# A change to a kernel

A Trainium2 kernel in raw Bass. Each change is traced through the code before it is run; then its result is given, and at the end why.

## The inputs

The reference program's inputs, by name, type and shape:

~~~text
x: float32 [8, 192, 48, 48]
L0_conv_in_proj_w: float32 [768, 192]
L0_conv_conv_w: float32 [384, 1, 3, 3]
L0_conv_conv_b: float32 [384]
L0_conv_x_proj_w: float32 [4, 44, 384]
L0_conv_dt_w: float32 [4, 384, 12]
L0_conv_dt_b: float32 [4, 384]
L0_conv_A_logs: float32 [1536, 16]
L0_conv_Ds: float32 [1536]
L0_conv_ln_w: float32 [384]
L0_conv_ln_b: float32 [384]
L0_conv_out_proj_w: float32 [192, 384]
L1_conv_w_qkv: float32 [576, 192]
L1_conv_b_qkv: float32 [576]
L1_conv_w_dw: float32 [576, 1, 3, 3]
L1_conv_b_dw: float32 [576]
L1_conv_w_proj: float32 [192, 192]
L1_conv_b_proj: float32 [192]
L1_conv_temperature: float32 [4, 1, 1]
~~~

## The kernel

This version passes the check below. Parts that the changes do not touch are left out, as marked.

~~~python
from contextlib import ExitStack
import numpy as np
import concourse.bass as bass
from concourse import mybir
F32 = mybir.dt.float32
BF16 = mybir.dt.bfloat16
ALU = mybir.AluOpType
ACT = mybir.ActivationFunctionType
ds = bass.ds
NB, C, H, W = 8, 192, 48, 48
L = H * W
CP = 96
CT = C // CP
DI = 384
J = DI // 128
K, N, R = 4, 16, 12
CH = 8 * W
NC = L // CH
# ... lines 19 to 23 left out
MT = L // 128
# ... lines 25 to 28 left out
U = 0
DTS = U + 2 * J * L
# ... lines 31 to 37 left out
DEL, DU, DBU, HB = (XS + i * JC for i in (0, 2, 4, 8))
SCAN_END = HB + NH * JC
STG = Y
HT = SCAN_END
CT_T = HT + JC
POOL_N = (0, 3, 6, 9)
TURN_N = (1, 4, 7, 10, 13)
DVE_N = tuple(i for i in range(N) if i not in POOL_N + TURN_N)
NP, ND, NT = len(POOL_N), len(DVE_N), 3 * len(TURN_N)
SUM_AT = {0: 3, 2: 4, 3: 6, 5: 7, 6: 9, 8: 10, 9: 12, 11: 13, 12: 14, 14: 16, 15: 17}
SUM_ORDER = tuple(sorted(SUM_AT, key=SUM_AT.get))
NS = len(SUM_ORDER)
ADD_AT = {5: 0, 8: 1, 11: 2}
DELTA_AT = {1: 0, 4: 1, 7: 2}
X_AT = {2: 0, 5: 1, 8: 2}
SOFT = ((3, "abs", 0), (4, "exp", 0), (5, "ln", 0), (6, "abs", 1), (7, "exp", 1), (8, "ln", 1),
        (9, "abs", 2), (10, "exp", 2), (11, "ln", 2))
SOFT_N = {(op, j): n + 1 for n, (i, op, j) in enumerate(SOFT)}
LN_AT = {i: j for i, op, j in SOFT if op == "ln"}
GM = 6
Z = 0
SQ = J * L
PADS = PAD + 4
V = 0
XP2 = V + PAIRS * L
XN1 = XP2 + 3 * PADS
AREA = SCAN_END + 2 * JC
X = AREA - CT * L
VT = X - MT * PAIRS * 128
KZ = VT - PAIRS * L
Q = KZ - PAIRS * L
PB = Q - 4 * QC
XPAD = J * L
XF = XPAD + PADS + 8
KS = XN1 + CT * L
SUMS = KS + 10 * MT
WQ = SUMS + 128
WPR = WQ + CT * QT * 128
XPAD2 = WPR + PAIRS * C + 4
# ... lines 77 to 82 stand in the diff
def build(nc, t, out):
    ctx = ExitStack()
    with ctx:
        def sb(name, shape, dt=F32):
            return ctx.enter_context(nc.sbuf_tensor(name, shape, dt))
        def sem(name):
            return ctx.enter_context(nc.semaphore(name))
        w_in = sb("w_in", [CP, CT, 2 * DI])
        w_xp = sb("w_xp", [128, J, 2, 128])
        w_dt = sb("w_dt", [128, K, DI])
        ident = sb("ident", [128, 128])
        a_neg = sb("a_neg", [128, J, K, N])
        d_skip = sb("d_skip", [128, J, K])
        d_sum = sb("d_sum", [128, J, 2])
        d_diag = sb("d_diag", [128, J, 128])
        w_cv = sb("w_cv", [128, J, 9])
        b_cv = sb("b_cv", [128, J])
        b_dt = sb("b_dt", [128, J, K])
        ln_w = sb("ln_w", [128, J])
        ln_b = sb("ln_b", [128, J])
        w_out = sb("w_out", [128, J, C])
        gmat = sb("gmat", [CP, CP])
        mean_m = sb("mean_m", [128, 128])
        b_qkv = sb("b_qkv", [128, QT])
        w_dw = sb("w_dw", [128, QT, 9])
        b_dw = sb("b_dw", [128, QT])
        b_pr = sb("b_pr", [CP, CT])
        t_q = sb("t_q", [128, PAIRS])
        t_all = sb("t_all", [128, HEADS])
        t_neg = sb("t_neg", [128, HEADS])
        hones = sb("hones", [128, 128])
        hind = sb("hind", [128, 2])
        ssel = sb("ssel", [128, 2])
        eps5 = sb("eps5", [128, 1])
        ntiny = sb("ntiny", [128, 1])
        stiny = sb("stiny", [128, 1])
        ones = sb("ones", [128, 1])
        ln_shift = sb("ln_shift", [128, 1])
        zeros = sb("zeros", [128, J])
# ... lines 122 to 139 left out
        ps = ctx.enter_context(nc.psum_tensor("ps", [128, 8, 512], F32))
        def ar(off, n, p0=0, p1=128):
            return area[p0:p1, off:off + n]
        u_v = ar(U, 2 * J * L).rearrange("p (o j l) -> p o j l", o=2, j=J)
        dts = ar(DTS, L)
        row_b = ar(ROWB, 2 * ROWS * CH).rearrange("p (s r l) -> p s r l", s=2, r=ROWS)
        row_c = ar(ROWC, 2 * ROWS * CH).rearrange("p (s r l) -> p s r l", s=2, r=ROWS)
        stage = ar(STG, 2 * L, 0, 4 * N).rearrange("p (o l) -> p o l", o=2)
# ... lines 148 to 153 left out
        c_t = ar(CT_T, 2 * MT * 32).rearrange("p (t n) -> p t n", n=32)
# ... lines 155 to 167 left out
        vt = ar(VT, PAIRS * MT * 128).rearrange("p (i m c) -> p i m c", i=PAIRS, m=MT)
        xp2 = [ar(XP2 + i * PADS, PAD).rearrange("p (h w) -> p h w", h=HP) for i in range(3)]
        kr = ar(KS, 2 * MT)
        kn = ar(KS + 2 * MT, PAIRS * 2 * MT).rearrange("p (i m) -> p i m", i=PAIRS)
        ksc = ar(KS + 6 * MT, PAIRS * 2 * MT).rearrange("p (i m) -> p i m", i=PAIRS)
# ... lines 173 to 202 left out
        xp_mm = sem("xp_mm")
        xp_ev = sem("xp_ev")
        xp_dv = sem("xp_dv")
# ... lines 206 to 209 left out
        da = sem("da")
        scan = sem("scan")
# ... lines 212 to 216 left out
        ct_mm = sem("ct_mm")
        ct_cp = sem("ct_cp")
# ... lines 219 to 225 left out
        dp_v = sem("dp_v")
# ... lines 227 to 260 left out
        loads = [
            (w_in[:], t["w_in"]), (w_xp[:], t["w_xp"]), (w_dt[:], t["w_dt"]),
# ... lines 263 to 265 left out
            (b_qkv[:], t["b_qkv"]), (w_dw[:], t["w_dw"]), (b_dw[:], t["b_dw"]),
            (b_pr[:], t["b_pr"]), (t_q[:], t["t_q"]), (t_all[:], t["t_all"]), (hones[:], t["hones"]),
            (hind[:], t["hind"]), (ssel[:], t["ssel"]),
        ]
        block = ctx.enter_context(nc.Block())
        def alone(e):
            e.sem_inc(passed, 1)
        def barrier(e, b, i):
            alone(e)
            e.drain().then_inc(phase, 1)
            e.wait_ge(phase, b * 8 + 4 * (i + 1))
        def wait_stored(e, b):
            e.wait_ge(stored, b * 16 + 16)
        def wait_conv(e, b, j):
            e.wait_ge(conv, b * 54 + (18 * j + 18))
        def wait_cv2(e, b, i):
            e.wait_ge(cv2, b * 108 + (18 * i + 18))
        def snap(e, v):
            return v if isinstance(v, int) else e.snap(v)
        def conv_taps(e, base, i, done, src, dst, w, bias):
            base = snap(e, base + 18 * i)
            acc = dst.rearrange("p (h w) -> p h w", h=H)
            for tap in range(9):
                dy, dx = divmod(tap, 3)
                for half in range(2):
                    r = H // 2 * half
                    a, x = acc[:, r:r + H // 2], src[:, r + dy:r + dy + H // 2, dx:dx + W]
                    if tap == 0:
                        e.tensor_scalar(a, x, w[:, i, 0:1], bias[:, i:i + 1], ALU.mult, ALU.add).then_inc(done, 1)
                    else:
                        e.wait_ge(done, base + (2 * tap - 1 + half))
                        e.scalar_tensor_tensor(out=a, in0=x, scalar=w[:, i, tap:tap + 1], in1=a,
                                               op0=ALU.mult, op1=ALU.add).then_inc(done, 1)
        def conv_qkv(e, b, i):
            p, kind = divmod(i, 3)
            e.wait_ge(qk_ev, b * 36 + (6 * i + 6 + 2))
            conv_taps(e, b * 108, i, cv2, xp2[i % 3], (v_v[:, p], q_v[:, p], kz[:, p])[kind], w_dw, b_dw)
        def copy_vt(e, b, p, g):
            n = (min(4 * g + 4, MT) - 4 * g) * 128
# ... lines 305 to 310 stand in the diff
            return u_v[:, 1, j].rearrange("p (w h) -> p w h", w=W), u_v[:, 0, j].rearrange("p (h w) -> p w h", h=H)
        def walk(e, body):
            order = [(k, c) for k in range(K) for c in range(NC)]
            for i, (k, c) in enumerate(order):
                body(k, c, c % 2, order[i - 1] if i else None, order[i + 1] if i + 1 < len(order) else None)
        def pos(k, c):
            return c * CH if k < 2 else (NC - 1) * CH - c * CH
        def rev(ap, k):
            return ap if k < 2 else ap[:, ::-1]
        def turn_at(m):
            for t, n in enumerate(TURN_N):
                if n + 1 <= m <= n + 3:
                    return n, 3 * t + m - n - 1, m - n - 1
            return None
        def ct_group(q):
            return q // 3, 8 * (q % 3), (8, 8, 2)[q % 3], (0, 1, 4, 5, 6, 7)[q]
        def y_chunk(k, c):
            if k % 2 == 0:
                return y_v[:, :, ds(pos(k, c), CH)]
            return y_v.rearrange("p j (h w) -> p j w h", h=H)[:, :, ds(c * 8 if k < 2 else (NC - 1) * 8 - c * 8, 8), :]
        def y_psum(k):
            p = ps[:, 5:8, 0:CH]
            return p if k % 2 == 0 else p.rearrange("p j (w h) -> p j w h", w=8)
        @block.sync
        def _(e):
            for dst, src in loads:
                e.dma_start(dst, src).then_inc(consts, 16)
            e.dma_start(xf, t["x"][0:1].rearrange("o (t p) l -> p (o t) l", p=CP)).then_inc(x_in, 16)
            def row_group(g, k, c, q, first, dst, landed):
                alone(e)
                e.dma_start(dst[:, q % 2], rows[k % 2:k % 2 + 1, 2 * N * (k // 2) + first + ROWS * q:
                                               2 * N * (k // 2) + first + ROWS * (q + 1), ds(pos(k, c), CH)]
                            .broadcast_to([128, ROWS, CH])).then_inc(landed[q % 2], 16)
            def b_group(g, k, c, q):
                e.wait_ge(dbus, g * 16 + (ROWS * q + ROWS))
                row_group(g, k, c, q, 0, row_b, b_in)
            def c_group(g, k, c, q):
                before = ROWS * ((q + 2) % 4) + ROWS
                e.wait_ge(hcp, g * NP + (NP * (q // 2) + sum(n < before for n in POOL_N)))
                alone(e)
                e.wait_ge(c_ps, g * ND + (ND * (q // 2) + sum(n < before for n in DVE_N)))
                row_group(g, k, c, q, N, row_c, c_in)
            def store_x(b, k, c):
                dst = xi_d[ds(b + 1, 1), k:k + 1].rearrange("o j p l -> p (o j l)")
                e.wait_ge(unit_ev, b * 2 * UC + c * 2 + (2 * NC * k + 1))
                alone(e)
# ... lines 357 to 359 left out
            def store_z(b, k, c):
                e.wait_ge(unit_ev, b * 2 * UC + c * 2 + (2 * NC * k + 2))
                alone(e)
                e.dma_start(z_d[ds(b + 1, 1), k:k + 1].rearrange("o j p l -> p (o j l)")[:, ds(c * CH, CH)], z_st[:])\
                    .then_inc(z_out, 16)
            def load_x(b, k, c):
                e.wait_ge(unit_mm, b * 2 * UC + c * 2 + (2 * NC * k + 2))
                alone(e)
                e.dma_start(xz[:], xn_d[ds(b + 1, 1)].rearrange("o p t l -> p (o t) l")[:, :, ds(c * CH, CH)])\
                    .then_inc(xz_in, 16)
            def scan_rows(b):
                e.wait_ge(xn_out, b * 16 + 16)
                alone(e)
                e.wait_ge(xp_dv, b * 12 + 3)
                alone(e)
                e.dma_start(rows[0][:, 0:CH], stage[:, 0, 0:CH]).then_inc(rows_out[0], 16)
                e.wait_ge(rows_out[0], b * 32 + 16)
                alone(e)
                b_group(e.snap(b * 24), 0, 0, 0)
                e.wait_ge(xp_dv, b * 12 + 8)
                alone(e)
                e.dma_start(rows[0][:, CH:L], stage[:, 0, CH:L]).then_inc(rows_out[0], 16)
                def body(k, c, par, last, nxt):
                    g = e.snap(b * 24 + (c + k * NC))
                    for q in range(4):
                        if q == 1 and last and last[0] < UK:
                            store_x(b, *last)
                            store_z(b, *last)
                        if q == 1 and k < UK:
                            load_x(b, k, c)
                        if q == 1 and k == UK and last[0] < UK:
                            e.wait_ge(dp_u, b * 24 + UC)
                            alone(e)
                            e.wait_ge(z_out, b * 16 * UC + 16)
                            alone(e)
# ... lines 395 to 397 left out
                        elif nxt:
                            if not last:
                                e.wait_ge(rows_out[0], b * 32 + 32)
                                alone(e)
                            if nxt[0] != k and nxt[0] == 1:
                                e.wait_ge(rows_out[1], b * 16 + 16)
                                alone(e)
                            b_group(g + 1, *nxt, 0)
                        c_group(g, k, c, q)
                        if q == 0 and not last:
                            e.wait_ge(xp_dv, b * 12 + 14)
                            alone(e)
                            e.dma_start(rows[1], stage[:, 1]).then_inc(rows_out[1], 16)
                walk(e, body)
            def image(b, nxt):
# ... lines 413 to 420 left out
                alone(e)
                e.dma_start(xn_d[ds(b + 2, 1)].rearrange("o p t l -> p (o t) l"), xf).then_inc(xn_out, 16)
                e.wait_ge(xi_out, b * 16 * UC + 16 * UC + 16)
                alone(e)
                e.wait_ge(n_mm, b * 14 + 14)
                alone(e)
                e.wait_ge(xi_top, 16)
                for j in range(J):
                    if j == 2:
                        e.wait_ge(conv, b * 54 + (54 + 18))
                        alone(e)
# ... lines 432 to 443 left out
            with e.Fori(0, NB - 2) as b:
                image(b, b + 2)
                alone(e)
            for b in range(NB - 2, NB):
                image(b, NB - 1)
                alone(e)
            e.wait_ge(stored, (NB + 1) * 16)
        @block.tensor
        def _(e):
            e.wait_ge(consts, 16 * len(loads))
            e.wait_ge(prepared, 13)
            def group_sum(n, step):
                e.wait_ge(gn_v, n * GN_OPS + (14 + 4 * step))
                e.matmul(ps[0:CP, 5, 8 * step:8 * step + CT], gmat[:], (gq[:], gmv[:, :, 0])[step == 0],
                         start=True, stop=True).then_inc(gn_p, 1)
            group_sum(0, 0)
            group_sum(0, 1)
            e.wait_ge(gn_v, GN_OPS)
            for j in range(J):
                if j:
                    e.wait_ge(in_ev, 3 * j)
                for q in range(3):
                    for s in range(2):
                        for k in range(CT):
                            m = e.matmul(ps[:, 2 * q + s, 0:CH], w_in[:, k, j * 128:(j + 1) * 128],
                                         xf[:, k, (2 * q + s) * CH:(2 * q + s + 1) * CH], start=k == 0, stop=k == CT - 1)
                    m.then_inc(in_mm, 1)
            e.wait_ge(in_ev, 9)
            for j in range(J):
                for c in range(NC):
                    e.wait_ge(z_ge, 6 * j + c + 1)
                    for k in range(CT):
                        m = e.matmul(ps[:, c, 0:CH], w_in[:, k, DI + j * 128:DI + (j + 1) * 128],
                                     xf[:, k, c * CH:(c + 1) * CH], start=k == 0, stop=k == CT - 1)
                    m.then_inc(z_mm, 1)
            e.wait_ge(z_ge, 24)
            group_sum(1, 0)
            group_sum(1, 1)
            e.wait_ge(gn_v, 2 * GN_OPS)
            def front(b):
                def x_proj(o, c):
                    if c == 0:
                        e.wait_ge(gel if o == 0 else uwh, b * 3 + 3)
# ... lines 487 to 494 stand in the diff
                    e.wait_ge(xp_ev, b * 12 + (6 * o + 8))
                    e.wait_ge(xp_dv, b * 12 + (6 * o + 8))
                    if o == 1:
                        e.wait_ge(dp_v, b * 72 + 3)
                    alone(e)
                    for q in range(3 * o, 3 * o + 3):
                        _, t0, n, bank = ct_group(q)
                        for i in range(n):
                            t = t0 + i
                            m = e.matmul(ps[:, bank, 64 * i:64 * i + 64], stage[:, o, t * 128:(t + 1) * 128],
                                         ident[0:4 * N, 0:4 * N], is_transpose=True)
                        m.then_inc(ct_mm, 1)
                for c in range(NC):
                    x_proj(0, c)
                    if c == 1:
                        e.wait_ge(xp_ev, b * 12 + 3)
                        e.wait_ge(x2s, b * 12 + 4)
                        for j in range(J):
                            e.matmul(ps[:, 5 + j, 0:CH], w_dt[64:128, 0, j * 128:(j + 1) * 128], dts[64:128, 0:CH],
                                     start=True, stop=True).then_inc(dp_mm, 1)
                for c in range(NC):
                    x_proj(1, c)
                    if c == 1:
                        turn_c(0)
                turn_c(1)
            def scan_phase(b):
# ... lines 521 to 527 stand in the diff
                        e.wait_ge(scan, g * 48 + (3 + 3 * n + 3))
                    e.wait_ge(turn_cp, g * NT + (NT + at))
                    for j in range(J):
                        i = e.matmul(ps[:, 0, j * 128:(j + 1) * 128], hb[:, n % NH, j, tt * 128:(tt + 1) * 128],
                                     ident[:], is_transpose=True)
                    i.then_inc(turn_mm, 1)
                def turned_sum(g, m):
                    n, at, tt = turn_at(m)
                    e.wait_ge(turn_cp, g * NT + (NT + at + 1))
                    for j in range(J):
                        i = e.matmul(ps[:, 5 + j, tt * 128:(tt + 1) * 128], ht[:, tt, j * 128:(j + 1) * 128], ident[:],
                                     start=False, stop=False)
                    i.then_inc(turn_sum, 1)
                def state_sum(g, i):
                    if i in POOL_N:
                        e.wait_ge(hcp, g * NP + (NP + POOL_N.index(i) + 1))
                    else:
                        e.wait_ge(hcs, g * ND + (1 + DVE_N.index(i) + 1))
                    for j in range(J):
                        if i == 0:
                            e.wait_ge(yev, g * 3 + (j + 1))
                        m = e.matmul(ps[:, 5 + j, 0:CH], ident[:], hb[:, i % NH, j], start=i == 0, stop=i == N - 1)
                    m.then_inc(ysum, 1)
                def slot(g, m):
                    for i in SUM_ORDER:
                        if SUM_AT[i] == m and i in POOL_N:
                            state_sum(g, i)
                    if turn_at(m):
                        turn(g, m)
                    if turn_at(m - 1):
                        turned_sum(g, m - 1)
                    for i in SUM_ORDER:
                        if SUM_AT[i] == m and i in DVE_N:
                            state_sum(g, i)
                def unit(k, h, gd, i):
                    e.wait_ge(hcs, gd + (1 + DVE_N.index((8, 12)[i]) + 1))
                    e.wait_ge(xz_in, h * 16 + 16)
                    for t in range(CT):
                        at = i * DI + k * 128
                        m = e.matmul(ps[:, 1, 0:CH], w_in[:, t, at:at + 128], xz[:, t], start=t == 0, stop=t == CT - 1)
                    m.then_inc(unit_mm, 1)
                def body(k, c, par, last, nxt):
                    g = e.snap(b * 24 + (c + k * NC))
                    gd = e.snap(g * ND)
                    h = e.snap(b * UC + (c + k * NC)) if k < UK else None
                    for m in range(N):
                        j = DELTA_AT.get(m) if nxt else None
                        if j is not None:
                            e.wait_ge(hcs, gd + (1, 2, 3)[j])
                            delta_tile(*nxt, j, 1)
                        if k < UK and m in UNIT_AT:
# ... lines 579 to 584 stand in the diff
                            if k == 0:
                                e.matmul(ps[:, 5 + j, 0:CH], d_diag[:, j], u_v[:, 0, j, ds(pos(k, c), CH)],
                                         start=False, stop=False)
                            else:
                                e.matmul(y_psum(k)[:, j], ident[:], y_chunk(k, c)[:, j], start=False, stop=False)
                walk(e, body)
                g = e.snap(b * 24 + 23)
                slot(g, N)
                slot(g, N + 1)
            def back(b):
                alone(e)
                with e.Fori(0, 3) as cc:
                    for s in range(2):
                        e.wait_ge(cen, b * 6 + cc * 2 + (s + 1))
                        for j in range(J):
                            m = e.matmul(ps[:, 6 + s, 0:CH], mean_m[:], y_v[:, j, ds(cc * 2 * CH + s * CH, CH)],
                                         start=j == 0, stop=j == J - 1)
                        m.then_inc(mu_mm, 1)
                def variance(c):
                    e.wait_ge(sqs, b * 6 + (c + 1))
                    e.wait_ge(nrm, b * 18 + (3 * c + 3))
                    for j in range(J):
                        m = e.matmul(ps[:, c % 2, 0:CH], mean_m[:], sq_v[:, j, c * CH:(c + 1) * CH],
                                     start=j == 0, stop=j == J - 1)
                    m.then_inc(var_mm, 1)
                def out_proj(c):
                    e.wait_ge(gate, b * 18 + (3 * c + 3))
                    for h in range(CT):
                        e.wait_ge(x1s, b * 12 + (2 * c + h + 1))
                        for j in range(J):
                            m = e.matmul(ps[0:CP, 2 + 2 * (c % 2) + h, 0:CH], w_out[:, j, h * CP:(h + 1) * CP],
                                         y_v[:, j, c * CH:(c + 1) * CH], start=j == 0, stop=j == J - 1)
                        m.then_inc(o_mm, 1)
                for c in range(NC):
                    variance(c)
                    if c >= 2:
                        out_proj(c - 2)
                out_proj(NC - 2)
                out_proj(NC - 1)
            def attention(b):
# ... lines 625 to 628 left out
                alone(e)
# ... lines 630 to 637 left out
                def transpose_v(p, g):
                    if g >= 2:
                        e.wait_ge(vt_ev, b * 10 + (5 * p + g - 1))
                    for m in range(4 * g, min(4 * g + 4, MT)):
# ... lines 642 to 651 left out
                def k_norms(p):
                    e.wait_ge(qsq, b * 4 + 2 * p + 2)
                    for m in range(MT):
# ... lines 655 to 662 left out
                for p in range(PAIRS):
# ... lines 664 to 700 left out
                    alone(e)
                    for c in range(3):
# ... lines 703 to 713 left out
                        def values(w):
# ... lines 715 to 718 left out
                            for s in range(2):
                                i = e.matmul(ps[64 * h:64 * h + 64, 6 + s, 0:CH], vt[:, p, m, 64 * h:64 * h + 64],
                                             pb[:, w % 4, s * CH:(s + 1) * CH], start=m == 0, stop=m == MT - 1)
                            i.then_inc(pv, 1)
                        scores(0)
                        for m in range(MT):
                            if m + 1 < MT:
# ... lines 726 to 749 left out
        def _(e):
# ... lines 751 to 767 left out
            for s, v in ((xp_dv, 2), (scan, 3), (hcs, 1), (yev, 3), (cen, 2), (x1s, 4), (x2s, 4), (nrm, 6), (stored, 16), (unit_mm, 2), (xi_out, 16),
# ... lines 769 to 773 left out
                    for i in range(6):
                        e.bn_stats(gst[:, k, i], x[:, k, i * CH:(i + 1) * CH]).then_inc(gn_v, 1)
            def groupnorm(n, q, x, xn):
                g = snap(e, n * GN_OPS)
                e.wait_ge(gn_v, g + 12)
                alone(e)
                for k in range(CT):
                    e.bn_aggr(gmv[:, k], gst[:, k].rearrange("p a c -> p (a c)")).then_inc(gn_v, 1)
                e.wait_ge(gn_v, g + 14)
                e.wait_ge(gn_p, n * 2 + 1)
                e.tensor_tensor(gdm[:], gmv[:, :, 0], ps[0:CP, 5, 0:CT], ALU.subtract).then_inc(gn_v, 1)
                e.tensor_copy(gmean[:], ps[0:CP, 5, 0:CT]).then_inc(gn_v, 1)
                e.wait_ge(gn_v, g + 16)
                e.tensor_tensor(gd2[:], gdm[:], gdm[:], ALU.mult).then_inc(gn_v, 1)
                e.wait_ge(gn_v, g + 17)
                e.tensor_tensor(gq[:], gd2[:], gmv[:, :, 1], ALU.add).then_inc(gn_v, 1)
                e.wait_ge(gn_a, n * 2 + 2)
                e.scalar_tensor_tensor(out=gnb[:, q], in0=gmean[:], scalar=-1.0, in1=grs[:, q],
                                       op0=ALU.mult, op1=ALU.mult).then_inc(gn_v, 1)
                e.wait_ge(gn_v, g + 19)
                for k in range(CT):
                    e.tensor_scalar(xn[:, k], x[:, k], grs[:, q, k:k + 1], gnb[:, q, k:k + 1],
                                    ALU.mult, ALU.add).then_inc(gn_v, 1)
            def conv_tiles(b, first=False):
                for j in range(J):
                    if first:
                        e.wait_ge(pad0, 3)
                        e.wait_ge(in_ev, 3 * j + 3)
                    else:
                        e.wait_ge(xi_in[j % 2], b * (16, 32)[j != 1] + (16 * (j // 2 + 1) - (16, 32)[j != 1]))
                    conv_taps(e, b * 54, j, conv, xpads[j % 2], u_v[:, 0, j], w_cv, b_cv)
            e.wait_ge(x_in, 16)
            channel_stats(xf)
            groupnorm(0, 0, xf, xf)
            conv_tiles(0, True)
            e.wait_ge(x_in, 32)
            channel_stats(xf)
            groupnorm(1, 0, xf, xf)
            def delta(g, par, j, bank=1):
# ... lines 813 to 851 stand in the diff
                    g16, g48, gd = e.snap(g * 16), e.snap(g * 48), e.snap(g * ND)
                    for i in range(N):
                        e.wait_ge(dbus, g16 + (8 + i + 1))
                        e.wait_ge(carry, g16 + (i + 13))
                        free, before = (i - NH) % N, i < NH
                        if free in TURN_N:
                            e.wait_ge(turn_mm, g * NT + ((NT, 0)[before] + 3 * TURN_N.index(free) + 3))
                        else:
                            e.wait_ge(ysum, g * NS + ((NS, 0)[before] + SUM_ORDER.index(free) + 1))
                        for j in range(J):
                            e.wait_ge(da, g48 + (3 * i + j + 1))
# ... lines 863 to 868 stand in the diff
                            times_c(g, i - 1)
                        if nxt and i in LN_AT:
                            delta(g + 1, 1 - par, LN_AT[i])
                def times_c(g, i):
                    if i not in DVE_N:
                        return
                    d = DVE_N.index(i)
                    e.wait_ge(scan, g * 48 + (3 + 3 * i + 3))
                    e.wait_ge(c_ps, g * ND + (ND + d + 1))
                    e.wait_ge(carry, g * 16 + (N + i + 1))
                    e.tensor_tensor(hb[:, i % NH], hb[:, i % NH], ps[:, 1:2, 0:CH].broadcast_to([128, J, CH]),
                                    ALU.mult).then_inc(hcs, 1)
                walk(e, body)
                times_c(e.snap(b * 24 + 23), N - 1)
            def back(b):
                alone(e)
                with e.Fori(0, 3) as cc:
                    for s in range(2):
                        o = y_v[:, :, ds(cc * 2 * CH + s * CH, CH)]
                        e.wait_ge(mu_mm, b * 6 + cc * 2 + (s + 1))
                        e.tensor_tensor(o, o, ps[:, 6 + s:7 + s, 0:CH].broadcast_to([128, J, CH]),
                                        ALU.subtract).then_inc(cen, 1)
                e.wait_ge(cen, b * 6 + 8)
                alone(e)
                def gated(c):
                    e.wait_ge(rsd, b * 12 + (2 * c + 2))
                    for j in range(J):
                        o = y_v[:, j, c * CH:(c + 1) * CH]
                        e.scalar_tensor_tensor(out=o, in0=o, scalar=ln_w[:, j:j + 1], in1=ps[:, c % 2, 0:CH],
                                               op0=ALU.mult, op1=ALU.mult).then_inc(nrm, 1)
                    e.wait_ge(z_ge, b * 3 + (24 + 3))
                    for j in range(J):
                        o = y_v[:, j, c * CH:(c + 1) * CH]
                        e.wait_ge(nrm, b * 18 + (6 + 3 * c + j + 1))
                        e.scalar_tensor_tensor(out=o, in0=o, scalar=ln_b[:, j:j + 1], in1=z_v[:, j, c * CH:(c + 1) * CH],
                                               op0=ALU.add, op1=ALU.mult).then_inc(gate, 1)
                def residual(c):
                    for h in range(CT):
                        xo = x_v[:, h, c * CH:(c + 1) * CH]
# ... lines 908 to 984 left out
        def _(e):
            e.wait_ge(consts, 16 * len(loads))
            e.activation(a_neg[:], a_neg[:], ACT.Exp).then_inc(exp_a, 1)
            for s, v in ((z_ge, 6), (qk_ev, 2), (ex, 3), (o_ev, 1), (xp_ev, 2), (c_ps, ND)):
                e.sem_inc(s, v)
            e.wait_ge(prepared, 13)
            def group_std(n, q):
                e.wait_ge(gn_p, n * 2 + 2)
                e.activation(glog[:], ps[0:CP, 5, 8:8 + CT], ACT.Ln, bias=eps5[0:CP]).then_inc(gn_a, 1)
                e.wait_ge(gn_a, n * 2 + 1)
                e.activation(grs[:, q], glog[:], ACT.Exp, scale=-0.5).then_inc(gn_a, 1)
            def pad_tile(j):
                for q in range(3):
                    e.wait_ge(in_mm, j * 3 + (q + 1))
                    e.activation(xpads[j % 2][:, 16 * q + 1:16 * q + 17, 1:1 + W].rearrange("p (a h) w -> p a h w", a=2),
                                 ps[:, 2 * q:2 * q + 2, 0:CH].rearrange("p a (h w) -> p a h w", w=W),
                                 ACT.Copy).then_inc(in_ev, 1)
            e.preload_act_table_set("natural_log_exp_and_others")
            group_std(0, 0)
            for j in range(J):
                if j == 2:
                    wait_conv(e, 0, 0)
                pad_tile(j)
            for j in range(J):
                for c in range(NC):
                    e.wait_ge(z_mm, 6 * j + c + 1)
                    e.activation(z_first[:, j, c * CH:(c + 1) * CH], ps[:, c, 0:CH], ACT.Copy).then_inc(z_ge, 1)
            group_std(1, 0)
            def softplus(g, par, k, op, j, bank=1, h=None):
                x, y = dlt[:, par, j], du[:, par, j]
                if op == "x":
                    e.wait_ge(dp_mm, g * 3 + (j + 1))
                    e.activation(x, ps[:, bank, 0:CH], ACT.Identity, bias=b_dt[:, j, k:k + 1]).then_inc(dp_rd, 1)
                elif op == "abs":
                    e.wait_ge(dp_rd, g * 3 + (j + 1))
                    e.activation(y, x, ACT.Abs).then_inc(dp_a, 1)
                elif op == "exp":
                    e.wait_ge(dp_a, g * 9 + SOFT_N["abs", j])
                    e.activation(y, y, ACT.Exp, scale=-1.0).then_inc(dp_a, 1)
                else:
                    e.wait_ge(dp_a, g * 9 + SOFT_N["exp", j])
                    if bank == 1 and j < 2:
                        e.wait_ge(dp_rd, g * 3 + (j + 2))
                    if bank == 1 and j == 2:
                        e.wait_ge(hcs, g * ND + (1 + DVE_N.index(8) + 1 - ND))
# ... lines 1030 to 1040 stand in the diff
                    wait_conv(e, b, j)
                    e.activation(u_v[:, 0, j], u_v[:, 0, j], ACT.Gelu).then_inc(gel, 1)
                e.preload_act_table_set("natural_log_exp_and_others")
# ... lines 1044 to 1059 stand in the diff
                    e.activation(hst[:, i], src, ACT.Copy).then_inc(carry, 1)
                def c_copy(g, i, nxt, h=None):
                    if i not in DVE_N:
                        return
                    if nxt and i == 2:
                        e.wait_ge(dp_rd, g * 3 + (3 + 1))
                    if h is not None and i == 14:
                        e.wait_ge(unit_ev, h * 2 + 2)
                    if nxt and i in (5, 8, 11):
                        e.wait_ge(dp_v, g * 3 + (3 + (i - 2) // 3))
                    d = DVE_N.index(i)
                    q = i // ROWS
                    e.wait_ge(c_in[q % 2], g * 32 + (16 * (q // 2) + 16))
                    e.wait_ge(hcs, g * ND + (d + 1))
                    e.activation(ps[:, 1, 0:CH], row_c[:, q % 2, i % ROWS], ACT.Copy).then_inc(c_ps, 1)
                def turned_product(g, k, c, m):
                    n, at, tt = turn_at(m)
                    t = c * 3 if k < 2 else (NC - 1) * 3 - c * 3
                    e.wait_ge(turn_mm, g * NT + (NT + at + 1))
                    e.wait_ge(turn_sum, g * NT + (NT + at - 2))
                    e.activation(ht[:, tt], ps[:, 0, 0:CH], ACT.Copy,
                                 scale=c_t[:, ds(t + (k % 2 * MT + tt), 1), k // 2 * N + n]).then_inc(turn_cp, 1)
                def unit_out(h, i):
                    e.wait_ge(unit_mm, h * 2 + (2 + i + 1))
                    e.wait_ge(xi_out if i == 0 else z_out, h * 16 + 16)
                    if i == 0:
                        e.activation(x_st[:, 1:9, 1:1 + W], ps[:, 1, 0:CH].rearrange("p (h w) -> p h w", w=W),
                                     ACT.Copy).then_inc(unit_ev, 1)
                    else:
                        e.activation(z_st[:], ps[:, 1, 0:CH], ACT.Copy).then_inc(unit_ev, 1)
                def store_y(g, k, c, j):
# ... lines 1091 to 1098 stand in the diff
                    h = e.snap(b * UC + (c + k * NC)) if k < UK else None
                    e.wait_ge(dp_v, g * 3 + 3)
                    for i in range(N):
                        if nxt and i == 3:
                            e.wait_ge(dbus, g16 + 8)
                        for j in range(J):
# ... lines 1105 to 1110 stand in the diff
                                store_y(g - 1, *last, j + 1)
                            if j == 1 and i < 2 and last:
                                turned_product(g - 1, *last, N - 1 + i)
                            elif j == 1 and turn_at(i - 1):
                                turned_product(g, k, c, i - 1)
                        if i == 0 and last:
                            hold_state(*last, N - 1)
                            c_copy(g - 1, N - 1, None)
                        if i >= 1:
                            hold_state(k, c, i - 1)
                        if k < UK and i - 1 in UNIT_AT:
                            unit_out(h, UNIT_AT.index(i - 1))
                        if nxt and i in LN_AT:
                            softplus(g + 1, 1 - par, nxt[0], "ln", LN_AT[i], h=h if i == 11 else None)
                        if i >= 1:
                            c_copy(g, i - 1, nxt, h)
                        if i == 2 and last:
                            if k == 0:
                                e.wait_ge(rows_out[0], b * 32 + 32)
                                e.wait_ge(rows_out[1], b * 16 + 16)
                            store_y(g - 1, *last, 0)
                        if nxt:
                            for at, op, j in SOFT:
                                if at == i and op != "ln":
                                    softplus(g + 1, 1 - par, nxt[0], op, j)
                walk(e, body)
                e.wait_ge(scan, b * 1152 + (1152 + 3))
                hold_state(K - 1, NC - 1, N - 1)
                g = e.snap(b * 24 + 23)
                c_copy(g, N - 1, None)
                turned_product(g, K - 1, NC - 1, N - 1)
                turned_product(g, K - 1, NC - 1, N)
                for j in range(J):
                    store_y(g, K - 1, NC - 1, j)
            def back(b):
                alone(e)
                e.preload_act_table_set("gelu_and_others")
                e.wait_ge(z_in, b * 16 + 16)
                for j in range(J):
# ... lines 1150 to 1162 left out
            def attention(b):
                group_std(b * 2 + 2, 1)
                def pad_qkv(i):
                    if i >= 3:
                        wait_cv2(e, b, i - 3)
                    alone(e)
# ... lines 1169 to 1192 left out
                def k_norms(p):
                    e.wait_ge(n_mm, b * 14 + (7 * p + 7))
                    root(ps[:, 2, 0:2 * MT], kn[:, p], ksc[:, p], ksc[:, p], k_ac, b * 6 + 3 * p)
                for p in range(PAIRS):
# ... lines 1197 to 1224 left out
                    alone(e)
                    for c in range(3):
                        turn = e.snap(b * 6 + (c + 3 * p))
                        base = e.snap(turn * 36)
                        for w in range(2 * MT):
# ... lines 1230 to 1235 left out
                        e.wait_ge(pv, base + (2 * MT + 4))
                        e.activation(q_v[:, p, ds(c * QC, QC)].rearrange("p (s l) -> p s l", s=2),
                                     ps[:, 6:8, 0:CH], ACT.Copy).then_inc(o_ev, 1)
# ... lines 1239 to 1248 left out
        def _(e):
# ... lines 1250 to 1261 left out
            def front(b):
                e.wait_ge(xn_out, b * 16 + 16)
                alone(e)
                o, u = column_copy(e, b, 1)
                e.tensor_tensor(o, u, ones[:, 0:1, None].broadcast_to([128, W, H]), ALU.mult).then_inc(uwh, 1)
            def scan_phase(b):
                def delta_u(g, par, k, c):
                    e.wait_ge(dp_v, g * 3 + 3)
                    e.tensor_tensor(du[:, par], dlt[:, par], u_v[:, k % 2, :, ds(pos(k, c), CH)], ALU.mult)\
# ... lines 1271 to 1290 left out
                def body(k, c, par, last, nxt):
# ... lines 1292 to 1306 left out
            def back(b):
                alone(e)
            def attention(b):
                alone(e)
# ... lines 1311 to 1323 left out
def layouts(i):
# ... lines 1325 to 1335 left out
    w_xp = np.zeros((2, 128, DI), f)
    w_dt = np.zeros((K, 128, DI), f)
    for k in range(K):
        a = k // 2
        w_xp[k % 2, 32 * a:32 * a + 2 * N] = xp[k, R:]
        w_xp[k % 2, 64 + 32 * a:64 + 32 * a + R] = xp[k, :R]
# ... lines 1342 to 1358 left out
    return {
        "x": i["x"].reshape(NB, C, L),
        "w_in": np.moveaxis(i["L0_conv_in_proj_w"].T.reshape(CT, CP, 2 * DI), 0, 1),
        "w_xp": col(np.moveaxis(w_xp, 2, 0)),
# ... lines 1363 to 1390 left out
~~~

## The check

Each version is built for the chip and then run in the instruction-level simulator with its race detector on. The run must end, and the outputs must be finite and agree with the reference within bounds. A version can fail by a data race, a semaphore race, a deadlock, NaN or inf, wrong values, a read of memory that it has not written, or a refusal by the build. The simulator fills memory that was never written with NaN and refuses most reads of bytes that still belong to an earlier tile.

## Change 1, to the kernel above

~~~diff
--- before.py
+++ after.py
@@ -77,6 +77,8 @@
 UK = 3
 UC = UK * NC
 UNIT_AT = (10, 14)
+LATE_ROWS = {(0, 2): 2, (1, 0): 3, (1, 2): 4, (2, 0): 5}
+LATE_STAGE = {(0, 0): 3, (0, 2): 4, (1, 0): 5}
 assert WQ >= ROWB and XPAD2 + PADS <= Y
 assert XN1 + CT * L <= Q and XF + CT * L <= PB and STG + 2 * L <= XS
 assert XF >= XPAD + L and XPAD == XP2 + L
@@ -305,6 +307,8 @@
             e.wait_ge(vt_mm, b * 10 + (5 * p + g + 1))
             e.activation(vt[:, p, 4 * g:min(4 * g + 4, MT)],
                          ps[:, 3 + g % 2, 0:n].rearrange("p (m c) -> p m c", c=128), ACT.Copy).then_inc(vt_ev, 1)
+        def xp_bank(o, c):
+            return 6 + c % 2 if o == 1 and c >= 2 else 2 * o + c % 2
         def column_copy(e, b, j):
             wait_conv(e, b, J - 1)
             e.wait_ge(gel, b * 3 + (j + 1))
@@ -487,8 +491,11 @@
                     if o == 0 or c >= 2:
                         e.wait_ge(xp_ev, b * 12 + (6 * o + c + 1))
                         e.wait_ge(xp_dv, b * 12 + (6 * o + c + 1))
+                    if o == 1 and c == 2:
+                        alone(e)
+                        e.wait_ge(dp_v, b * 72 + 3)
                     for j in range(J):
-                        m = e.matmul(ps[:, 2 * o + c % 2, 0:CH], w_xp[:, j, o], u_v[:, o, j, c * CH:(c + 1) * CH],
+                        m = e.matmul(ps[:, xp_bank(o, c), 0:CH], w_xp[:, j, o], u_v[:, o, j, c * CH:(c + 1) * CH],
                                      start=j == 0, stop=j == J - 1)
                     m.then_inc(xp_mm, 1)
                 def turn_c(o):
@@ -521,7 +528,7 @@
                 def delta_tile(k, c, j, bank=0):
                     e.matmul(ps[:, bank, 0:CH], w_dt[:, k, j * 128:(j + 1) * 128], dts[:, ds(pos(k, c), CH)],
                              start=True, stop=True).then_inc(dp_mm, 1)
-                e.wait_ge(ct_cp, b * GM + GM)
+                e.wait_ge(ct_cp, b * GM + 3)
                 def turn(g, m):
                     n, at, tt = turn_at(m)
                     if tt == 0:
@@ -579,6 +586,9 @@
                             unit(k, h, gd, UNIT_AT.index(m))
                         if m < 2 and last:
                             slot(g - 1, N + m)
+                        if m == 3 and not last:
+                            alone(e)
+                            e.wait_ge(ct_cp, b * GM + GM)
                         slot(g, m)
                         if m in ADD_AT:
                             j = ADD_AT[m]
@@ -813,39 +823,37 @@
                 e.wait_ge(dp_a, g * 9 + SOFT_N["ln", j])
                 e.scalar_tensor_tensor(out=dlt[:, par, j], in0=dlt[:, par, j], scalar=0.0, in1=ps[:, bank, 0:CH],
                                        op0=ALU.max, op1=ALU.add).then_inc(dp_v, 1)
+            def stage_rows(b, o, c):
+                e.wait_ge(xp_mm, b * 12 + (6 * o + c + 1))
+                e.tensor_copy(stage[:, o, c * CH:(c + 1) * CH], ps[0:4 * N, xp_bank(o, c), 0:CH]).then_inc(xp_dv, 1)
+            def c_columns(b, q):
+                o, t0, n, bank = ct_group(q)
+                e.wait_ge(ct_mm, b * GM + (q + 1))
+                for a in range(2):
+                    m = e.tensor_copy(c_t[:, o * MT + t0:o * MT + t0 + n, N * a:N * a + N],
+                                      ps[:, bank, 0:64 * n].rearrange("p (t r) -> p t r", r=4 * N)
+                                      [:, :, 2 * N * a + N:2 * N * a + 2 * N])
+                m.then_inc(ct_cp, 1)
             def front(b):
                 def by_columns(j):
                     o, u = column_copy(e, b, j)
                     e.tensor_copy(o, u).then_inc(uwh, 1)
-                def stage_rows(o, c):
-                    e.wait_ge(xp_mm, b * 12 + (6 * o + c + 1))
-                    e.tensor_copy(stage[:, o, c * CH:(c + 1) * CH], ps[0:4 * N, 2 * o + c % 2, 0:CH]).then_inc(xp_dv, 1)
-                def c_columns(o):
-                    for q in range(3 * o, 3 * o + 3):
-                        _, t0, n, bank = ct_group(q)
-                        e.wait_ge(ct_mm, b * GM + (q + 1))
-                        for a in range(2):
-                            m = e.tensor_copy(c_t[:, o * MT + t0:o * MT + t0 + n, N * a:N * a + N],
-                                              ps[:, bank, 0:64 * n].rearrange("p (t r) -> p t r", r=4 * N)
-                                              [:, :, 2 * N * a + N:2 * N * a + 2 * N])
-                        m.then_inc(ct_cp, 1)
                 e.wait_ge(xn_out, b * 16 + 16)
                 alone(e)
                 by_columns(0)
-                stage_rows(0, 0)
+                stage_rows(b, 0, 0)
                 by_columns(2)
                 for c in range(1, NC):
-                    stage_rows(0, c)
+                    stage_rows(b, 0, c)
                 for j in range(J):
                     delta(e.snap(b * 24), 0, j, 5 + j)
-                stage_rows(1, 0)
-                stage_rows(1, 1)
+                stage_rows(b, 1, 0)
+                stage_rows(b, 1, 1)
                 wait_stored(e, b)
                 alone(e)
-                c_columns(0)
-                for c in range(2, NC):
-                    stage_rows(1, c)
-                c_columns(1)
+                for q in range(3):
+                    c_columns(b, q)
+                stage_rows(b, 1, 2)
             def scan_phase(b):
                 def body(k, c, par, last, nxt):
                     g = e.snap(b * 24 + (c + k * NC))
@@ -863,6 +871,10 @@
                             e.tensor_tensor_scan(rev(hb[:, i % NH, j], k), rev(ps[:, 2 + j, 0:CH], k),
                                                  rev(dbu[:, i % NH, j], k), hst[:, i, j:j + 1],
                                                  ALU.mult, ALU.add).then_inc(scan, 1)
+                            if not last and (i, j) in LATE_STAGE:
+                                stage_rows(b, 1, LATE_STAGE[i, j])
+                            if not last and i == 2:
+                                c_columns(b, 3 + j)
                         if i == 0 and last:
                             times_c(g - 1, N - 1)
                         if i >= 1:
@@ -1030,11 +1042,11 @@
                     if h is not None:
                         e.wait_ge(unit_ev, h * 2 + 1)
                     e.activation(ps[:, bank, 0:CH], y, ACT.Ln, bias=1.0).then_inc(dp_a, 1)
+            def dt_rows(b, o, c):
+                e.wait_ge(xp_mm, b * 12 + (6 * o + c + 1))
+                e.activation(dts[64 - 64 * o:128 - 64 * o, c * CH:(c + 1) * CH], ps[64:128, xp_bank(o, c), 0:CH],
+                             ACT.Copy).then_inc(xp_ev, 1)
             def front(b):
-                def dt_rows(o, c):
-                    e.wait_ge(xp_mm, b * 12 + (6 * o + c + 1))
-                    e.activation(dts[64 - 64 * o:128 - 64 * o, c * CH:(c + 1) * CH], ps[64:128, 2 * o + c % 2, 0:CH],
-                                 ACT.Copy).then_inc(xp_ev, 1)
                 alone(e)
                 e.preload_act_table_set("gelu_and_others")
                 for j in range(J):
@@ -1044,16 +1056,16 @@
                 g0 = e.snap(b * 24)
                 e.wait_ge(z_out, b * 16 * UC + 16)
                 e.wait_ge(xn_out, b * 16 + 16)
-                dt_rows(0, 0)
-                dt_rows(0, 1)
+                dt_rows(b, 0, 0)
+                dt_rows(b, 0, 1)
                 for j in range(J):
                     softplus(g0, 0, 0, "x", j, 5 + j)
                 for n, (_, op, j) in enumerate(SOFT):
                     if n % 2 == 0 and n < 8:
-                        dt_rows(0, 2 + n // 2)
+                        dt_rows(b, 0, 2 + n // 2)
                     softplus(g0, 0, 0, op, j, 5 + j)
-                for c in range(NC):
-                    dt_rows(1, c)
+                dt_rows(b, 1, 0)
+                dt_rows(b, 1, 1)
             def scan_phase(b):
                 def hold_state(k, c, i):
                     src = zeros[:] if isinstance(c, int) and c == NC - 1 else hb[:, i % NH, :, CH - 1 if k < 2 else 0]
@@ -1091,8 +1103,10 @@
                     e.wait_ge(ysum, g * NS + 2 * NS)
                     e.wait_ge(turn_sum, g * NT + 2 * NT)
                     e.activation(y_chunk(k, c)[:, j], y_psum(k)[:, j], ACT.Copy).then_inc(yev, 1)
-                e.wait_ge(xp_dv, b * 12 + 14)
-                e.wait_ge(ct_cp, b * GM + GM)
+                e.wait_ge(xp_dv, b * 12 + 10)
+                e.wait_ge(xp_ev, b * 12 + 10)
+                alone(e)
+                e.wait_ge(ct_cp, b * GM + 3)
                 def body(k, c, par, last, nxt):
                     g = e.snap(b * 24 + (c + k * NC))
                     g16, g48 = e.snap(g * 16), e.snap(g * 48)
@@ -1105,6 +1119,10 @@
                             e.wait_ge(scan, g48 + (3 * i + j + 1))
                             e.activation(ps[:, 2 + j, 0:CH], dlt[:, par, j], ACT.Exp,
                                          scale=a_neg[:, j, k, i:i + 1]).then_inc(da, 1)
+                            if not last and (i, j) in LATE_ROWS:
+                                dt_rows(b, 1, LATE_ROWS[i, j])
+                            if not last and (i, j) == (2, 2):
+                                e.wait_ge(ct_cp, b * GM + GM)
                             if nxt and j == 0 and i in X_AT:
                                 softplus(g + 1, 1 - par, nxt[0], "x", X_AT[i])
                             if j < 2 and i == 3 and last:
~~~

### Trace

1. Hunks in order.
- New tables LATE_ROWS and LATE_STAGE.
- `xp_bank(o, c)`: o=0 gives banks 0,1. o=1 gives 2,3 for c=0,1, then 6,7,6,7 for c=2..5.
- TensorE `x_proj`: new bank, and `dp_v` awaited before (1,2).
- TensorE `scan_phase`: entry wait on `ct_cp` falls from 6 to 3, and the wait for 6 moves to m=3 of the first chunk.
- VectorE: `stage_rows` and `c_columns` are hoisted. Stage chunks 3..5 and column groups 3..5 move into the first scan chunk.
- ScalarE: `dt_rows` is hoisted. o=1 chunks 2..5 move into the scan. Entry waits become `xp_dv` 10, `xp_ev` 10, `ct_cp` 3, with `ct_cp` 6 at (2,2).

2. Counts for b=0. `xp_dv` and `xp_ev` both start at 2 and gain 12 per image, so value 8 means all of o=0 is evacuated, 10 adds (1,0) and (1,1), and 14 means all.
`x_proj(1,c)` for c>=2 waits for `6 * o + c + 1` on both: 9, 10, 11, 12 for c=2..5.
Value 11 means nine evacuations, so (1,2) has left bank 6 before (1,4) writes it. Value 12 means (1,3) has left bank 7 before (1,5). Both readers are counted.

3. Are banks 6 and 7 free at (1,2)? Their last front users are the delta tiles in banks 5..7: TensorE writes, the ScalarE `Ln` writes, and the VectorE `delta` reads. `delta` increments `dp_v` last, and `e.wait_ge(dp_v, b * 72 + 3)` now stands before (1,2). ScalarE's own first-chunk wait, `dp_v, g * 3 + 3` with g = 24b, is the same number, so 3 does mean the front deltas are complete. VectorE runs those deltas before `stage_rows(b, 1, 0)`, so no cycle arises.

4. Does the scan's exp in banks 2..4 collide with late evacuations? Banks 2 and 3 held (1,0) and (1,1). ScalarE waits for `xp_dv` 10 and `xp_ev` 10, so both are read out by both engines. Bank 4 held column group q=2, and `ct_cp` 3 covers q=0..2 (banks 0,1,4). Each `c_columns` call increments once, on its second copy. The queue is in order, but completion of the first copy rests on strict FIFO for VectorE, which the Trainium skill's PSUM page states for the ScalarE and VectorE queues. The old layout with banks 2,3 for (1,2..5) would have collided; the new banks avoid that.

5. Deadlock, walking the first chunk.
- TensorE after `turn_c(0)`: (1,2) needs `xp` 9 and `dp_v`, and (1,3) needs 10. Both need only front work.
- VectorE front: groups 0..2, then stage (1,2) on `xp_mm` 9. `xp_dv` becomes 11.
- ScalarE: exp (0,0), (0,1), (0,2), then `dt_rows` 2. `xp_ev` becomes 11.
- VectorE (0,0): scan, stage 3 (`xp_mm` 10), `xp_dv` 12. (0,2): stage 4 needs `xp_mm` 11, that is (1,4), needing `xp_ev` 11, given after exp (0,2), which VectorE's scan (0,2) already needed.
- ScalarE (1,0): waits on scan (0,0) (3 initial plus one), exp, `dt_rows` 3, `xp_ev` 12. Its matmul needs only step-2 values.
- VectorE (1,0): scan, stage 5 needs (1,5), which needs `xp_ev` 12 and `xp_dv` 12; both are given. `xp_dv` reaches 14.
- ScalarE (1,2): `dt_rows` 4 needs `xp_mm` 11. (2,0): `dt_rows` 5 needs 12. `xp_ev` reaches 14.
No wait points forward.

6. Does ScalarE at (2,0) stick on softplus "x" before reaching (2,2)? It waits on `dp_mm` from TensorE's `delta_tile` at m=1, behind `turn_c(1)`. That needs `xp_ev` 14 and `xp_dv` 14. The call `dt_rows(b, 1, LATE_ROWS[i, j])` stands in the text before the softplus call, so 14 is reached. TensorE then issues the transposes, passes `ct_cp` 3, and issues the delta tile; `hcs` starts at 1, meeting `gd + 1`. Had the two statements been swapped, this would hang; in the printed order it does not.

7. VectorE at i=2: `c_columns(b, 3 + j)` waits on `ct_mm` 4..6, from transposes needing only the above. ScalarE's wait for 6 comes after exp (2,2), which feeds scan (2,2), after which group 5 is copied. TensorE's wait at m=3 blocks only work from slot 3 on, and slots 0..2 hold just `turn` at m=2. VectorE needs none of slot 3 to finish i=2.

8. Sync engine: `xp_dv` 14 is awaited after `c_group(g, k, c, 0)`. Lines 395 to 397 are left out, so which b_group is issued before it is not fully shown. The row group for n=0..3 (`b_group(..., 0)`) is certainly issued in `scan_rows` before the walk, and reaching 14 needs scans (0,*) and (1,0) only. GpSimd's first rows therefore suffice; its own body is left out.

9. TensorE before m=3 with banks still in use: `delta_tile` writes bank 1 and `turn` writes bank 0. Groups q=0,1 sat there, covered by `ct_cp` 3. Banks 5..7 are first accumulated at `SUM_AT` 0:3 with `start=i == 0`, after the m=3 wait for 6. `turned_sum(g, 2)` also falls at m=3, after that start. Transposes q=3..5 use 5,6,7: bank 5 is free by `dp_v`, banks 6 and 7 by `xp` 14.

10. SBUF. Late `dt_rows` write `dts[0:64]`, while a scan `delta_tile` reads all 128 rows. TensorE has passed `xp_ev` 14 in `turn_c(1)` by then. The front deltas read only `dts[64:128]`.
`stage` lies at Y, where `store_y` writes. The first `store_y` is in the second chunk, after ScalarE's `ct_cp` 6, which follows the transposes and, by VectorE order, the stage copies. The row DMAs are held by `rows_out[0]` 32 and `rows_out[1]` 16 before `store_y(g - 1, *last, 0)`.
`STG + 2 * L <= XS` keeps scan buffers off the stage.

11. `c_t` readers: `turned_product` first runs at i=3, after the ScalarE wait at (2,2). `hold_state` and `c_copy` do not touch it. `c_t` writes follow `wait_stored` in VectorE order, as before.

12. PSUM quadrants: VectorE reads partitions 0..63 of bank 6 or 7 and ScalarE 64..127. The Trainium skill's PSUM page says different quadrants of one bank run clean. ScalarE's copy from partitions 64.. to 0.. has the same operands as before, apart from the bank.

13. Names: `stage_rows`, `c_columns` and `dt_rows` are defined before both users; every call now passes b. `not last` is true only in the first chunk, and LATE keys total 4 row chunks (2..5) and 3 stage chunks (3..5), with stage 2 in front. All twelve increments per image remain.

14. Weighing. No fault found. The riskiest new access is the o=1 projection in banks 6 and 7 beside the y accumulators, closed by `e.wait_ge(ct_cp, b * GM + GM)` at m=3; the tightest liveness point is ScalarE (2,0), closed by statement order. Residual risk lies in left-out GpSimd lines. The forecast is that the version passes.

Verdict before the run: it passes the check (chance of passing: 86 in 100).

### Result

The version passed the check. It also gave the right result on a Trainium2 chip.

## Why change 1 passed

A near version failed with a data race:

~~~text
RaceCondition: Single-core race (core 0)
WRITE(ps) without proper synchronization with prior op READ(ps) which is Activation instruction #54, but this WRITE is only synchronized with Activation instructions through #53.
Prior Instruction I-24178 : ACT Activation wait:S[xp_mm]>=R[Activation_tmp_24175] out=[dt.float32@area_set+13824:[[45312, 64], [1, 384]]] in=[dt.float32@ps_set+263168:[[4096, 64], [1, 384]], 0, 1, 0] func=ActivationFunctionType.Copy  update:S[xp_ev]++1
[cut]
~~~

From that version to this one:

~~~diff
--- before.py
+++ after.py
@@ -529,5 +529,5 @@
                     e.matmul(ps[:, bank, 0:CH], w_dt[:, k, j * 128:(j + 1) * 128], dts[:, ds(pos(k, c), CH)],
                              start=True, stop=True).then_inc(dp_mm, 1)
-                e.wait_ge(ct_cp, b * GM + GM)
+                e.wait_ge(ct_cp, b * GM + 3)
                 def turn(g, m):
                     n, at, tt = turn_at(m)
@@ -587,4 +587,7 @@
                         if m < 2 and last:
                             slot(g - 1, N + m)
+                        if m == 3 and not last:
+                            alone(e)
+                            e.wait_ge(ct_cp, b * GM + GM)
                         slot(g, m)
                         if m in ADD_AT:
@@ -1102,4 +1105,6 @@
                     e.activation(y_chunk(k, c)[:, j], y_psum(k)[:, j], ACT.Copy).then_inc(yev, 1)
                 e.wait_ge(xp_dv, b * 12 + 10)
+                e.wait_ge(xp_ev, b * 12 + 10)
+                alone(e)
                 e.wait_ge(ct_cp, b * GM + 3)
                 def body(k, c, par, last, nxt):
~~~

The weakest place is the first ScalarE exp into bank 2. Bank 2 has just held `x_proj(1, 0)`, which `dt_rows(b, 1, 0)` reads on the same engine. The line that keeps it right is `e.wait_ge(xp_ev, b * 12 + 10)`: 2 initial plus 8 evacuations, so (1,0) and (1,1) have left banks 2 and 3.

The near version lacked that line. Its message names an Activation read at `ps_set+263168` = 64 × 4096 + 1024, which is partition 64, bank 2, with `xp_ev` as update: `dt_rows(b, 1, 0)`. The writer is not printed; it is likely the exp of `ps[:, 2 + j, 0:CH]` at j=0. Waiting for `ct_cp` 3 proves only `xp_ev` 8, which `turn_c(0)` waited for, and that stops short of (1,0). In the original kernel `ct_cp` 6 followed `xp_ev` 14 through `turn_c(1)`, and so covered it. With that writer, the message means that ScalarE's own order does not synchronize its later write.

The other differing lines matter too. With `ct_cp` 6 at TensorE's entry, the delta tile that ScalarE awaits at (2,0) would stand behind column copies that need exp (2,2): by the code a deadlock, though the near run's printed message reports only the race.

The trace in hindsight. The forecast was right. Step 4 decided it: it asked whether exp in banks 2..4 meets late evacuations and closed it with `xp_dv` 10, `xp_ev` 10 and `ct_cp` 3. The near run shows that the `xp_ev` wait is needed. Steps 6 and 7 closed the liveness of the moved `ct_cp` 6, though step 6 credited statement order and did not name the lowered entry wait as equally necessary. Step 8 rested partly on left-out lines, as did the residual GpSimd doubt; the pass settles both for the simulator and the reported chip run.

To carry over. When a wait is lowered so that work can overlap, recompute what the old value proved transitively, including completion of the waiting engine's own earlier reads of a PSUM bank that it rewrites. Then check that no producer of the remaining count stands behind the wait.
